# A change to a kernel

A Trainium2 kernel in raw Bass. Each change is traced through the code before it is run; then its result is given, and at the end why.

## The inputs

From the reference program:

~~~python
kernel_name = 'mk_xattn_ffn_d2_seqx_r8_9b742b'
~~~

The reference program's inputs, by name, type and shape:

~~~text
x: float32 [128, 64, 128]
ctx_1024: float32 [128, 64, 128]
mask_SxS2_ik0: int32 [64, 64]
mask_Bx1x1xS2_if1: int32 [128, 1, 1, 64]
L0_xattn_Wq: float32 [128, 128]
L0_xattn_bq: float32 [128]
L0_xattn_Wk: float32 [128, 128]
L0_xattn_bk: float32 [128]
L0_xattn_Wv: float32 [128, 128]
L0_xattn_bv: float32 [128]
L0_xattn_Wo: float32 [128, 128]
L0_xattn_bo: float32 [128]
L0_ffn_Wr: float32 [8, 128]
L0_ffn_Wqkv: float32 [8, 128, 384]
L0_ffn_Wo: float32 [8, 128, 128]
L1_xattn_sa_wq: float32 [128, 128]
L1_xattn_sa_bq: float32 [128]
L1_xattn_sa_wk: float32 [128, 128]
L1_xattn_sa_bk: float32 [128]
L1_xattn_sa_wv: float32 [128, 128]
L1_xattn_sa_bv: float32 [128]
L1_xattn_sa_wo: float32 [128, 128]
L1_xattn_sa_bo: float32 [128]
L1_xattn_ca_wq: float32 [128, 128]
L1_xattn_ca_bq: float32 [128]
L1_xattn_ca_wk: float32 [128, 128]
L1_xattn_ca_bk: float32 [128]
L1_xattn_ca_wv: float32 [128, 128]
L1_xattn_ca_bv: float32 [128]
L1_xattn_ca_wo: float32 [128, 128]
L1_xattn_ca_bo: float32 [128]
L1_xattn_ff_w1: float32 [128, 512]
L1_xattn_ff_b1: float32 [512]
L1_xattn_ff_w2: float32 [512, 128]
L1_xattn_ff_b2: float32 [128]
L1_xattn_g1: float32 [128]
L1_xattn_b1: float32 [128]
L1_xattn_g2: float32 [128]
L1_xattn_b2: float32 [128]
L1_xattn_g3: float32 [128]
L1_xattn_b3: float32 [128]
L1_ffn_router_w: float32 [16, 128]
L1_ffn_bias: float32 [16]
L1_ffn_gate_w: float32 [16, 128, 128]
L1_ffn_up_w: float32 [16, 128, 128]
L1_ffn_down_w: float32 [16, 128, 128]
L1_ffn_sh_gate_w: float32 [128, 256]
L1_ffn_sh_up_w: float32 [128, 256]
L1_ffn_sh_down_w: float32 [256, 128]
~~~

## The kernel

This version passes the check below. Parts that the changes do not touch are left out, as marked.

~~~python
from contextlib import ExitStack
import numpy as np
import concourse.bass as bass
from concourse import mybir
F32 = mybir.dt.float32
BF16 = mybir.dt.bfloat16
I32 = mybir.dt.int32
F32R = mybir.dt.float32r
ALU = mybir.AluOpType
ACT = mybir.ActivationFunctionType
AX = mybir.AxisListType
P = 128
D = 128
S = 64
BATCH = 128
H = 16
DH = D // H
TILES = 4
GB = 2 * TILES
TOK = TILES * P
NG = BATCH // GB
# ... lines 22 to 48 left out
def attention_phase(nc, ps, C, x_res, y_res, x_in, ctx_in, q_mask, key_mask, a, ahead=()):
# ... lines 50 to 53 left out
    with ExitStack() as ctx:
        def sb(name, shape, dt=F32):
            return ctx.enter_context(nc.sbuf_tensor(f"{name}{a}", shape, dt))
        sem = ctx.enter_context(Signals(nc, f"a{a}_"))
# ... lines 58 to 61 left out
        ident, headmask = C["ident"], C["headmask"]
# ... lines 63 to 72 left out
        veps = sb("veps", [P, TILES])
        rstd = sb("rstd", [P, TILES])
# ... lines 75 to 78 left out
        on = sb("on", [P, 2, 2, D])
# ... lines 80 to 119 left out
        var_eps = sem("var_eps")
        rstd_done = sem("rstd_done")
# ... lines 122 to 154 left out
        passed = sem("passed")
        block = ctx.enter_context(nc.Block())
        @block.sync
        def _(sp):
            def loads(g, s):
# ... lines 160 to 166 left out
                if a == 2:
                    km = key_mask[bass.ds(g * GB, GB), :]
                    sp.dma_start(kmi[0:64, s], km.partition_broadcast(64)).then_inc(m_loaded[s], 16)
# ... lines 170 to 173 left out
            if cross:
                loads(0, 0)
                loads(1, 1)
                for buffer, array, loaded_ahead in ahead:
                    sp.dma_start(buffer, array).then_inc(loaded_ahead, 16)
                with sp.Fori(0, NG // 2 - 1) as i:
                    for s in (0, 1):
                        sp.wait_ge(prep_ready, nth(i * 2 + s, NP, nr("cT")))
                        sp.sem_inc(passed, 1)
                        if a == 2:
                            sp.wait_ge(kmask_bias, nth(i * 2 + s))
                            sp.sem_inc(passed, 1)
                        loads(i * 2 + (s + 2), s)
        @block.gpsimd
        def _(pool):
            def rows_of(g):
                return tiles_of(x_res if a == 0 else y_res, g)
            def inputs_of(g, s, first):
                if pre_norm:
                    pool.wait_ge(var_eps, nth(g))
                    nc.gpsimd.tensor_tensor(rstd[:, :], veps[:, :], C["mhalf"][:, 0:TILES], ALU.pow
                                            ).then_inc(rstd_done, 1)
                else:
                    if not first:
                        pool.wait_ge(prep_ready, nth(g - 2, NP, nr("xT")))
                        pool.sem_inc(passed, 1)
                    nc.gpsimd.tensor_copy(xn[:, s], rows_of(g)).then_inc(xn_ready, 1)
            def with_bias(g, s, first):
# ... lines 202 to 205 left out
                if a == 1 or not first:
                    pool.sem_inc(passed, 1)
                nc.gpsimd.tensor_tensor(xb[:, s], xn[:, s] if a == 1 else rows_of(g), across(bo, TILES), ALU.add
                                        ).then_inc(xb_ready, 1)
            def spread_keys(g, s):
                pool.wait_ge(prep_copied, nth(g, NP, nr("k")))
                pool.sem_inc(passed, 1)
# ... lines 213 to 216 left out
            def finish(g, m):
                if post_norm:
# ... lines 219 to 222 left out
                    nc.gpsimd.tensor_tensor(zg2[:, m], z2[:, m], across(gam, 2), ALU.mult).then_inc(zg_done, 1)
                    pool.wait_ge(zg_done, nth(g, 2, m))
                    pool.sem_inc(passed, 1)
# ... lines 226 to 240 left out
            def prep(g, s):
                inputs_of(g, s, True)
                spread_keys(g, s)
                with_bias(g, s, True)
            pipelined(pool, NG, prep, step)
        @block.scalar
        def _(act):
            def copy_round(g, n, out):
                act.wait_ge(prep_ready, nth(g, NP, n))
                nc.scalar.copy(out, PREP).then_inc(prep_copied, 1)
# ... lines 251 to 291 left out
            def prep(g, s):
                for v in range(UNITS):
                    prep_slot(g, s, v)
# ... lines 295 to 312 left out
        def _(dve):
            def norm_stats(g, s):
# ... lines 315 to 322 left out
                dve.sem_inc(passed, 1)
# ... lines 324 to 327 left out
                nc.vector.tensor_scalar(veps[:, :], mv[:, :, 1], EPS, None, ALU.add).then_inc(var_eps, 1)
            def norm_apply(g, s):
                if not pre_norm:
                    return
                dve.wait_ge(rstd_done, nth(g))
# ... lines 333 to 336 left out
            def key_mask_of_next(g, s):
# ... lines 338 to 340 left out
                nc.vector.tensor_scalar(kmb[:, s], kmi[:, s], 0.0, NEG, ALU.is_equal, ALU.mult).then_inc(kmask_bias, 1)
# ... lines 342 to 368 left out
            def spread_key(g, s, j):
                if j == min(spread_by_dve):
                    dve.wait_ge(prep_copied, nth(g, NP, nr("k")))
                    dve.sem_inc(passed, 1)
# ... lines 373 to 390 left out
            def residual(g, s, m):
# ... lines 392 to 396 left out
                if not post_norm:
                    nc.vector.tensor_tensor(tiles_of(x_res, g, 2 * m, 2), pr, xs, ALU.add).then_inc(resid_done, 1)
                    return
                nc.vector.tensor_tensor(t1[:, m], pr, xs, ALU.add).then_inc(resid_done, 1)
# ... lines 401 to 405 left out
                dve.sem_inc(passed, 1)
# ... lines 407 to 409 left out
            def normalise(g, m):
# ... lines 411 to 413 left out
                nc.vector.tensor_scalar(se2[:, m], sd2[:, m], EPS, None, ALU.add).then_inc(std2_eps, 1)
# ... lines 415 to 421 left out
            def prep(g, s):
                norm_stats(g, s)
                key_mask_of_next(g, s)
                norm_apply(g, s)
                for j in spread_by_dve:
                    spread_key(g, s, j)
                copy_q(g, s)
# ... lines 429 to 472 left out
        def _(pe):
# ... lines 474 to 503 left out
            def scores(g, s, u):
                t, w = u // 2, u % 2
                if u == 0:
                    pe.wait_ge(prep_copied, nth(g, NP, nr("q")))
                    pe.sem_inc(passed, 1)
                    pe.wait_ge(act_spread, (g + 1) * len(spread_by_act))
                    pe.sem_inc(passed, 1)
                    pe.wait_ge(dve_spread, (g + 1) * len(spread_by_dve))
                    pe.sem_inc(passed, 1)
                    pe.wait_ge(pool_spread, g + 1)
                    pe.sem_inc(passed, 1)
# ... lines 515 to 530 left out
            def weigh(g, s, u, first):
                t, w = u // 2, u % 2
                m = t // 2
                if u % 4 == 0 and not (first and m == 0):
                    pe.wait_ge(onT_copied, g * 2 + (m - 1))
                if u == 0:
                    pe.wait_ge(prep_copied, (g + 1) * NP)
                pe.wait_ge(e_ready, nth(g, UNITS, u))
                for c in range(4):
                    for bb in (0, 1):
                        r = w ^ bb
                        col = ((t % 2) * H + r * HH + 2 * c) * 16
                        last = nc.tensor.matmul(OB[m][64 * bb:64 * bb + 64, col:col + 32],
                                                ex[:, u % 2, c, bb * S:(bb + 1) * S],
                                                vblk[:, s, 2 * t + bb, 4 * r + c, :], start=True, stop=True)
                if u % 4 == 3:
                    last.then_inc(o_ready, 1)
# ... lines 548 to 560 left out
            def prep(g, s):
                for v in range(UNITS):
                    prep_slot(g, s, v, True)
# ... lines 564 to 606 left out
def nth(g, n=1, k=0):
    return g * n + (k + 1)
def tiles_of(t, g, k=0, n=TILES):
    return t[:, bass.ds(g * TILES + k, n), :]
def across(row, n):
    return row.unsqueeze(1).broadcast_to((P, n, D))
def relu_phase(nc, ps, C, x_res, y_res, ahead):
    F = 4
    with ExitStack() as ctx:
        def sb(name, shape, dt=F32):
            return ctx.enter_context(nc.sbuf_tensor("ff_" + name, shape, dt))
        sem = ctx.enter_context(Signals(nc, "ff_"))
# ... lines 619 to 622 left out
        yT = sb("yT", [P, 2, TOK])
# ... lines 624 to 636 left out
        XB = [ps[:, i, :] for i in (6, 7)]
        yn_ready = sem("yn_ready")
        yb_ready = sem("yb_ready")
        yT_ready = sem("yT_ready")
        yT_copied = sem("yT_copied")
# ... lines 642 to 649 left out
        rstd_done = sem("rstd_done")
# ... lines 651 to 654 left out
        passed = sem("passed")
        block = ctx.enter_context(nc.Block())
        @block.sync
        def _(sp):
            for buffer, array, loaded_ahead in ahead:
                sp.dma_start(buffer, array).then_inc(loaded_ahead, 16)
        @block.gpsimd
        def _(pool):
            def prep(g, s):
                nc.gpsimd.tensor_tensor(yb[:, s], tiles_of(y_res, g), across(C["ff2b"], TILES), ALU.add
                                        ).then_inc(yb_ready, 1)
            def step(g, s, first, more):
                pool.wait_ge(moments, nth(g))
                nc.gpsimd.tensor_tensor(sd[:, :], mv[:, :, 1], C["half"][:, 0:TILES], ALU.pow).then_inc(std_done, 1)
# ... lines 669 to 671 left out
                nc.gpsimd.tensor_tensor(zg[:, :, :], z[:, :, :], across(C["g3"], TILES), ALU.mult).then_inc(zg_done, 1)
                pool.wait_ge(zg_done, nth(g))
                pool.sem_inc(passed, 1)
                if not first:
                    pool.wait_ge(x_done, g)
                    pool.sem_inc(passed, 1)
                nc.gpsimd.tensor_tensor(zb[:, s], zg[:, :, :], across(C["b3"], TILES), ALU.add).then_inc(zb_done, 1)
            pipelined(pool, NG, prep, step)
        @block.scalar
        def _(act):
            def copy_rows(g, s):
                nc.scalar.copy(yn[:, s], tiles_of(y_res, g)).then_inc(yn_ready, 1)
            def copy_yT(g, s):
                act.wait_ge(yT_ready, nth(g))
                nc.scalar.copy(yT[:, s], XB[s]).then_inc(yT_copied, 1)
            def prep(g, s):
                copy_rows(g, s)
                copy_yT(g, s)
# ... lines 690 to 701 left out
        def _(pe):
            def prep(g, s):
                pe.wait_ge(yn_ready, nth(g))
                for t in range(TILES):
                    last = nc.tensor.transpose(XB[s][:, t * P:(t + 1) * P], yn[:, s, t, :], C["ident"])
                last.then_inc(yT_ready, 1)
            def step(g, s, first, more):
                pe.wait_ge(yT_copied, nth(g))
                for c in range(F):
                    nc.tensor.matmul(HB[c], w1[:, c], yT[:, s], start=True, stop=True).then_inc(h_ready, 1)
# ... lines 712 to 724 left out
        def _(dve):
            def add_to_x(g, s):
                dve.wait_ge(zb_done, nth(g))
                xs = tiles_of(x_res, g)
                nc.vector.tensor_tensor(xs, zb[:, s], xs, ALU.add).then_inc(x_done, 1)
            def step(g, s, first, more):
# ... lines 731 to 741 left out
                dve.sem_inc(passed, 1)
# ... lines 743 to 748 left out
                nc.vector.tensor_scalar(se[:, :], sd[:, :], EPS, None, ALU.add).then_inc(std_eps, 1)
                dve.wait_ge(std_eps, nth(g))
                nc.vector.reciprocal(rs[:, :], se[:, :]).then_inc(rstd_done, 1)
                dve.wait_ge(rstd_done, nth(g))
                for t in range(TILES):
                    last = nc.vector.tensor_scalar(z[:, t, :], t1[:, t, :], mv[:, t, 0:1], rs[:, t:t + 1],
                                                   ALU.subtract, ALU.mult)
                last.then_inc(z_done, 1)
                if not more:
                    add_to_x(g, s)
            pipelined(dve, NG, lambda g, s: None, step)
# ... lines 760 to 766 stand in the diff
        sem = ctx.enter_context(Signals(nc, "moe_"))
        gate_hi = sb("gate_hi", [P, K, D], F32R)
        gate_lo = sb("gate_lo", [P, K, D], F32R)
        up_hi = sb("up_hi", [P, K, D], F32R)
        up_lo = sb("up_lo", [P, K, D], F32R)
        x_hi = sb("x_hi", [P, 2, TOK], F32R)
        x_lo = sb("x_lo", [P, 2, TOK], F32R)
        xn = sb("xn", [P, 2, TILES, D])
        xnT = sb("xnT", [P, 2, TOK])
        stats = sb("stats", [P, TILES, 6])
        mv = sb("mv", [P, TILES, 2])
# ... lines 778 to 787 stand in the diff
        score = sb("score", [P, TE])
        biased = sb("biased", [P, TE])
        hi2 = sb("hi2", [P, TE // 2])
        lo2 = sb("lo2", [P, TE // 2])
        top = sb("top", [P, TILES * 4])
        mid = sb("mid", [P, TILES * 4])
# ... lines 794 to 803 left out
        kept = sb("kept", [P, TE])
        masked = sb("masked", [P, TE])
        egt = sb("egt", [P, TILES, E, E])
        eeq = sb("eeq", [P, TILES, E, E])
        rank = sb("rank", [P, TE])
        w = sb("w", [P, TE])
# ... lines 810 to 821 stand in the diff
        x_split = sem("x_split")
        stats_done = sem("stats_done")
        moments = sem("moments")
        var_eps = sem("var_eps")
        rstd_done = sem("rstd_done")
        xn_ready = sem("xn_ready")
        xT_ready = sem("xT_ready")
        xT_copied = sem("xT_copied")
        logits_ready = sem("logits_ready")
# ... lines 831 to 844 stand in the diff
            return t[:, :].rearrange("p (t e) -> p t e", e=E).unsqueeze(3).broadcast_to((P, TILES, E, E))
        def all_others(t):
            return t[:, :].rearrange("p (t e) -> p t e", e=E).unsqueeze(2).broadcast_to((P, TILES, E, E))
        def by_tile(t):
            return t[:, :, :, :].rearrange("p t e j -> p t (e j)")
        def before(g, n):
# ... lines 851 to 878 stand in the diff
                pool.wait_ge(routing, before(g, 22))
                nc.gpsimd.tensor_tensor(by_tile(egt), by_tile(egt), by_tile(eeq), ALU.add).then_inc(routing, 1)
            def split_weights():
                for i in range(K // CH):
                    part = slice(i * CH, (i + 1) * CH)
                    pool.wait_ge(w_high, i + 1)
# ... lines 885 to 919 stand in the diff
            def copy_xT(g, s):
                act.wait_ge(xT_ready, nth(g))
                nc.scalar.copy(x_hi[:, s], XB).then_inc(x_high, 1)
                nc.scalar.copy(xnT[:, s], XB).then_inc(xT_copied, 1)
            def route_exp(g, s):
                act.wait_ge(logits_ready, nth(g))
                nc.scalar.activation(ex[:, :], RB, ACT.Exp, scale=-1.0).then_inc(exp_done, 1)
            def high_weights():
                for i in range(K // CH):
                    part = slice(i * CH, (i + 1) * CH)
# ... lines 930 to 962 stand in the diff
            def make_xT(g, s):
                pe.wait_ge(xn_ready, nth(g))
                for t in range(TILES):
                    last = nc.tensor.transpose(XB[:, t * P:(t + 1) * P], xn[:, s, t, :], C["ident"])
                last.then_inc(xT_ready, 1)
            def logits(g, s):
                pe.wait_ge(xT_copied, nth(g))
                for t in range(TILES):
# ... lines 971 to 996 stand in the diff
                return nc.tensor.matmul(out, hi, x, start=False, stop=True)
            def step(g, s, first, more):
                pe.wait_ge(x_split, nth(g))
                for k in range(K):
# ... lines 1001 to 1022 stand in the diff
            V = nc.vector
            def norm_stats(g, s):
                for t in range(TILES):
                    last = V.bn_stats(stats[:, t, :], tiles_of(x_res, g, t, 1))
                last.then_inc(stats_done, 1)
                dve.wait_ge(stats_done, g + 1)
                dve.sem_inc(passed, 1)
# ... lines 1030 to 1033 left out
                V.tensor_scalar(veps[:, :], mv[:, :, 1], EPS, None, ALU.add).then_inc(var_eps, 1)
            def norm_apply(g, s):
                dve.wait_ge(rstd_done, nth(g))
                for t in range(TILES):
                    last = V.tensor_scalar(xn[:, s, t:t + 1, :], tiles_of(x_res, g, t, 1), mv[:, t, 0:1],
# ... lines 1039 to 1046 left out
            def route(g, s, parts):
# ... lines 1048 to 1052 left out
                t16 = lambda t: t[:, :].rearrange("p (t e) -> p t e", e=E)
                spread = lambda t: t[:, :].unsqueeze(2).broadcast_to((P, TG, 4))
                glow = C["glowmask"].rearrange("p (g j) -> p g j", j=4).unsqueeze(1).broadcast_to((P, TILES, 4, 4))
                if 0 in parts:
                    dve.wait_ge(exp_done, nth(g))
                    V.tensor_scalar(one_ex[:, :], ex[:, :], 1.0, None, ALU.add).then_inc(routing, 1)
# ... lines 1059 to 1061 left out
                    V.tensor_tensor(biased[:, :], score[:, :], C["rbias"], ALU.add).then_inc(routing, 1)
# ... lines 1063 to 1073 left out
                if 2 in parts:
# ... lines 1075 to 1077 left out
                    V.tensor_tensor(gsc[:, :], top[:, :], sec[:, :], ALU.add).then_inc(routing, 1)
# ... lines 1079 to 1082 left out
                if 3 in parts:
                    dve.wait_ge(routing, before(g, 12))
                    V.tensor_tensor(ge4(gtie), ge4(geq), glow, ALU.mult).then_inc(routing, 1)
                    dve.wait_ge(routing, before(g, 13))
                    V.tensor_tensor(gall[:, :], ggt[:, :], gtie[:, :], ALU.add).then_inc(routing, 1)
                    dve.wait_ge(routing, before(g, 14))
                    V.tensor_reduce(grank[:, :], groups_of(gall), AX.X, ALU.add).then_inc(routing, 1)
                    dve.wait_ge(routing, before(g, 15))
                    V.tensor_scalar(gin[:, :], grank[:, :], 2.0, None, ALU.is_lt).then_inc(routing, 1)
                if 4 in parts:
                    dve.wait_ge(routing, before(g, 16))
                    V.tensor_scalar(gout[:, :], gin[:, :], -1.0, None, ALU.add).then_inc(routing, 1)
                    dve.wait_ge(routing, before(g, 17))
                    V.tensor_tensor(groups_of(kept), groups_of(biased), spread(gin), ALU.mult).then_inc(routing, 1)
                    dve.wait_ge(routing, before(g, 18))
                    V.tensor_tensor(groups_of(masked), groups_of(kept), spread(gout), ALU.add).then_inc(routing, 1)
# ... lines 1099 to 1103 left out
                if 6 in parts:
                    dve.wait_ge(routing, before(g, 23))
                    V.tensor_reduce(rank[:, :], egt[:, :, :, :].rearrange("p t e j -> p (t e) j"), AX.X,
                                    ALU.add).then_inc(routing, 1)
                    dve.wait_ge(routing, before(g, 24))
                    V.scalar_tensor_tensor(w[:, :], rank[:, :], 4.0, score[:, :], ALU.is_lt,
                                           ALU.mult).then_inc(routing, 1)
                    dve.wait_ge(routing, before(g, 25))
                    V.tensor_reduce(wsum[:, :], t16(w), AX.X, ALU.add).then_inc(routing, 1)
                if 7 in parts:
                    dve.wait_ge(routing, before(g, 26))
                    V.tensor_scalar(wsume[:, :], wsum[:, :], 1e-20, None, ALU.add).then_inc(routing, 1)
# ... lines 1116 to 1122 stand in the diff
                norm_apply(g, s)
# ... lines 1124 to 1172 stand in the diff
    GT = 8
    NB = 2 * GT
    N = BATCH // NB
    ASCALE = float(D) ** -0.5
    with ExitStack() as ctx:
        def sb(name, shape, dt=F32):
            return ctx.enter_context(nc.sbuf_tensor("ch_" + name, shape, dt))
        sem = ctx.enter_context(Signals(nc, "ch_"))
# ... lines 1181 to 1183 left out
        veps = sb("veps", [P, GT])
        rstd = sb("rstd", [P, GT])
# ... lines 1186 to 1230 left out
        var_eps = sem("var_eps")
        rstd_done = sem("rstd_done")
# ... lines 1233 to 1267 left out
        passed = sem("passed")
        block = ctx.enter_context(nc.Block())
        @block.gpsimd
        def _(pool):
            def prep(g, s):
                pool.wait_ge(var_eps, nth(g))
                nc.gpsimd.tensor_tensor(rstd[:, :], veps[:, :], C["mhalf"][:, :], ALU.pow).then_inc(rstd_done, 1)
            two_halves(pool, N, prep, lambda g, s, more: prep(g + 1, 1 - s) if more else None)
        @block.tensor
        def _(pe):
            def transpose4(out, tiles4, width=P):
                for n, t in enumerate(tiles4):
                    last = nc.tensor.transpose(out[0:width, n * P:(n + 1) * P], t, C["ident"])
# ... lines 1281 to 1296 left out
            def make_token_rows(g, s):
                pe.wait_ge(choosing, (g + 1) * NC)
                pe.wait_ge(prep_copied, g * NP + 2)
                pe.sem_inc(passed, 1)
                transpose4(prep_bank(3), [slot[:, r * S:(r + 1) * S] for r in range(4)], S).then_inc(prep_ready, 1)
                pe.wait_ge(prep_copied, g * NP + 3)
                pe.sem_inc(passed, 1)
# ... lines 1304 to 1332 left out
            def prep(g, s):
                make_xT(g, s)
                make_logits(g, s)
                make_token_rows(g, s)
                make_gathered(g, s)
                make_trig(g, s)
                make_pickT(g, s)
# ... lines 1340 to 1417 left out
            pe.wait_ge(w_loaded, 32)
            pipelined(pe, N, prep, step)
        @block.scalar
        def _(act):
# ... lines 1422 to 1428 left out
            def prep_exp(g, s):
                act.wait_ge(prep_ready, nth(g, NP, 2))
                A.activation(ex[:, :], prep_bank(2)[:, 0:4 * S], ACT.Exp, scale=-1.0).then_inc(prep_copied, 1)
# ... lines 1432 to 1457 left out
            def prep(g, s):
                prep_front(g, s)
                prep_exp(g, s)
                prep_token_rows(g, s)
                prep_gathered(g, s)
                prep_trig(g, s)
                prep_pickT(g, s)
# ... lines 1465 to 1469 left out
            def copy_qkT(g, h):
                act.wait_ge(qkT_ready, nth(g, 2, h))
                A.copy(qT[:, h], bank(4 + 6 * h))
                A.copy(kT[:, h], bank(5 + 6 * h)).then_inc(qkT_copied, 1)
            def exps(g, h):
                act.wait_ge(shifted, nth(g, 2, h))
                A.activation(pe_[:, h], dif[:, h], ACT.Exp, scale=ASCALE).then_inc(e_ready, 1)
            def copy4(g, h, ready, out, n, copied):
                act.wait_ge(ready, nth(g, 2, h))
                A.copy(out.rearrange("p e n -> p (e n)"), bank(n)).then_inc(copied, 1)
# ... lines 1480 to 1518 left out
        def _(dve):
            V = nc.vector
            def norm(g, s):
# ... lines 1522 to 1525 left out
                dve.sem_inc(passed, 1)
# ... lines 1527 to 1530 left out
                V.tensor_scalar(veps[:, :], mv[:, :, 1], EPS, None, ALU.add).then_inc(var_eps, 1)
                dve.wait_ge(rstd_done, nth(g))
# ... lines 1533 to 1537 left out
            def choose(g, s, part):
                by_r = lambda t: t[:, :].rearrange("p (r k) -> p r k", k=S)
                wide = lambda t: t.unsqueeze(2).broadcast_to((P, 4, S))
                if part == 0:
                    dve.wait_ge(prep_copied, nth(g, NP, 2))
                    V.tensor_scalar(ex1[:, :], ex[:, :], 1.0, None, ALU.add).then_inc(choosing, 1)
# ... lines 1544 to 1546 left out
                    dve.sem_inc(passed, 1)
# ... lines 1548 to 1550 left out
                if part == 1:
# ... lines 1552 to 1556 left out
                    V.tensor_reduce(ngt[:, :], by_r(gt), AX.X, ALU.add).then_inc(choosing, 1)
                if part == 2:
                    dve.wait_ge(choosing, nth(g, NC, 5))
                    V.tensor_tensor_scan(ceq[:, :], C["resetmask"], eq[:, :], 0.0, ALU.mult, ALU.add).then_inc(choosing, 1)
                    dve.wait_ge(choosing, nth(g, NC, 6))
                    V.tensor_tensor(by_r(tot), by_r(ceq), wide(ngt[:, :]), ALU.add).then_inc(choosing, 1)
                    dve.wait_ge(choosing, nth(g, NC, 7))
                    V.scalar_tensor_tensor(tied[:, :], tot[:, :], float(KC), eq[:, :], ALU.is_le, ALU.mult).then_inc(choosing, 1)
                if part == 3:
                    dve.wait_ge(choosing, nth(g, NC, 8))
                    V.tensor_tensor(chosen[:, :], tied[:, :], gt[:, :], ALU.add).then_inc(choosing, 1)
                    dve.wait_ge(choosing, nth(g, NC, 9))
                    V.tensor_tensor_scan(count[:, :], C["resetmask"], chosen[:, :], 0.0, ALU.mult, ALU.add).then_inc(choosing, 1)
                    dve.wait_ge(choosing, nth(g, NC, 10))
                    V.tensor_tensor(slot[:, :], count[:, :], chosen[:, :], ALU.mult).then_inc(choosing, 1)
# ... lines 1572 to 1585 left out
            def prep(g, s):
                norm(g, s)
                for part in range(4):
                    choose(g, s, part)
                make_pick(g, s)
            def rotate(g, s, h):
# ... lines 1592 to 1595 left out
                V.tensor_tensor(rot1[:, h], qkv[:, es, 0:2, 0:64], cos2, ALU.mult).then_inc(rotated1, 1)
                V.tensor_tensor(rot2[:, h, :, :, 0:32], qkv[:, es, 0:2, 32:64], sins[0], ALU.mult)
                V.tensor_tensor(rot2[:, h, :, :, 32:64], qkv[:, es, 0:2, 0:32], sins[1], ALU.mult).then_inc(rotated2, 1)
                dve.wait_ge(rotated1, nth(g, 2, h))
                dve.wait_ge(rotated2, nth(g, 2, h))
                V.tensor_tensor(qkv[:, es, 0:2, 0:64], rot1[:, h], rot2[:, h], ALU.add).then_inc(rotated, 1)
            def shift(g, h):
                dve.wait_ge(s_ready, nth(g, 2, h))
                V.tensor_tensor(sm[:, h], bank(12 + h).rearrange("p (e n) -> p e n", n=P),
                                C["negmask"].unsqueeze(1).broadcast_to((P, 4, P)), ALU.add).then_inc(s_masked, 1)
# ... lines 1606 to 1610 left out
            def normalise(g, h):
                dve.wait_ge(e_ready, nth(g, 2, h))
                V.tensor_reduce(sums[:, h], pe_[:, h], AX.X, ALU.add).then_inc(sum_done, 1)
# ... lines 1614 to 1651 left out
def setup_phase(nc, ps, C, pack_in, q_mask, pack, work):
    with ExitStack() as ctx:
        sem = ctx.enter_context(Signals(nc, "setup_"))
# ... lines 1655 to 1664 left out
        def _(sp):
            sp.dma_start(pack[:, :], pack_in).then_inc(pack_loaded, 16)
            for r in (0, 1):
                sp.dma_start(work["qmi"][64 * r:64 * r + 64, :], q_mask).then_inc(qmask_loaded, 16)
        @block.tensor
        def _(pe):
# ... lines 1671 to 1674 left out
        def _(dve):
# ... lines 1676 to 1683 left out
            for b in (0, 1):
                nc.vector.tensor_copy(C["identb"][:, S * b:S * b + S], C["ident"][0:S, 0:S]).then_inc(consts_set, 1)
            dve.wait_ge(qmask_loaded, 32)
            nc.vector.tensor_scalar(C["qmask"][:, :], work["qmi"][:, :], 0.0, NEG, ALU.is_equal, ALU.mult
                                    ).then_inc(qbias_done, 1)
            dve.wait_ge(qbias_done, 1)
            nc.vector.tensor_reduce(work["any"][:, 0:1], C["qmask"][:, :], AX.X, ALU.max).then_inc(qany_done, 1)
            dve.wait_ge(qany_done, 1)
            nc.vector.tensor_scalar(work["any"][:, 1:2], work["any"][:, 0:1], 0.0, SCALE, ALU.is_equal, ALU.mult
                                    ).then_inc(qany_done, 1)
            dve.wait_ge(qany_done, 2)
            nc.vector.tensor_scalar(work["diag"][0:64, :], C["ident"][0:64, 0:64], work["any"][0:64, 1:2], None, ALU.mult
# ... lines 1696 to 1702 stand in the diff
        ps = ctx.enter_context(nc.psum_tensor("ps", [P, 8, 512], F32))
        pack = sb("pack", [P, PACK])
        x_res = sb("x_res", [P, NG * TILES, D])
        C = {"pack": pack}
        for n, (at, w) in COLS.items():
            C[n] = pack[:, at:at + w]
        C["identb"] = sb("identb", [S, P], BF16)
        C["oneb"] = sb("oneb", [P, P], BF16)
        C["mhalf"] = sb("mhalf", [P, 8])
        C["half"] = sb("half", [P, 8])
        C["qmask"] = sb("qmask", [P, S], BF16)
        C["qscale"] = sb("qscale", [P, S])
        work = {"qmi": sb("qmi", [P, S], I32), "ones": sb("ones", [P, P]), "any": sb("qany", [P, 2]),
                "diag": sb("qdiag", [P, S])}
        setup_phase(nc, ps, C, pack_in, q_mask, pack, work)
        with ExitStack() as early:
            wqkv = early.enter_context(nc.sbuf_tensor("wqkv", [P, 8, 3 * D], F32))
            woe = early.enter_context(nc.sbuf_tensor("woe", [P, 8, D], F32))
            chosen_w_loaded = ctx.enter_context(nc.semaphore("chosen_w_loaded"))
            attention_phase(nc, ps, C, x_res, None, x_in, ctx_in, q_mask, key_mask, 0,
                            [(wqkv[:, :, :], wqkv_in, chosen_w_loaded), (woe[:, :, :], woe_in, chosen_w_loaded)])
            choice_phase(nc, ps, C, x_res, wqkv, woe, chosen_w_loaded)
        y_res = sb("y_res", [P, NG * TILES, D])
        attention_phase(nc, ps, C, x_res, y_res, x_in, ctx_in, q_mask, key_mask, 1)
        attention_phase(nc, ps, C, x_res, y_res, x_in, ctx_in, q_mask, key_mask, 2)
        gate, up, down = (sb(n, [P, K, D]) for n in ("gate", "up", "down"))
        w_loaded = [ctx.enter_context(nc.semaphore(f"w_loaded{i}")) for i in range(K // CH)]
# ... lines 1730 to 1736 stand in the diff
    a = {k: np.ascontiguousarray(v) for k, v in inputs.items()}
    pack = np.zeros((P, PACK), np.float32)
    def put(name, v, off=0):
        v = np.asarray(v, np.float32)
        v = v.reshape(v.shape[0], -1)
        at = COLS[name][0] + off
# ... lines 1743 to 1745 left out
    for i, (w, b, flip) in enumerate(attn):
# ... lines 1747 to 1751 left out
        put(f"a{i}", np.broadcast_to(a[b.format("o")], (P, D)), 4 * D)
# ... lines 1753 to 1771 left out
    put("rbias", np.broadcast_to(np.tile(a["L1_ffn_bias"], TILES), (P, 64)))
    put("lowmask", np.broadcast_to(np.tril(np.ones((16, 16)), -1).reshape(1, -1), (P, 256)))
    put("glowmask", np.broadcast_to(np.tril(np.ones((4, 4)), -1).reshape(1, -1), (P, 16)))
    def experts(name, shared):
        return np.concatenate([shared, a["L1_ffn_" + name]]).transpose(1, 0, 2).copy()
    arrays = {
        "x": a["x"].reshape(-1, D), "ctx": a["ctx_1024"].reshape(-1, D), "q_mask": a["mask_SxS2_ik0"],
        "key_mask": a["mask_Bx1x1xS2_if1"].reshape(BATCH, S), "pack": pack,
        "wqkv": a["L0_ffn_Wqkv"].transpose(1, 0, 2).copy(), "woe": a["L0_ffn_Wo"].transpose(1, 0, 2).copy(),
        "gate": experts("gate_w", a["L1_ffn_sh_gate_w"].reshape(D, 2, D).transpose(1, 0, 2)),
        "up": experts("up_w", a["L1_ffn_sh_up_w"].reshape(D, 2, D).transpose(1, 0, 2)),
        "down": experts("down_w", a["L1_ffn_sh_down_w"].reshape(2, D, D)),
    }
# ... lines 1785 to 1790 stand in the diff
~~~

## The check

Each version is built for the chip and then run in the instruction-level simulator with its race detector on. The run must end, and the outputs must be finite and agree with the reference within bounds. A version can fail by a data race, a semaphore race, a deadlock, NaN or inf, wrong values, a read of memory that it has not written, or a refusal by the build. The simulator fills memory that was never written with NaN and refuses most reads of bytes that still belong to an earlier tile.

## Change 1, to the kernel above

~~~diff
--- before.py
+++ after.py
@@ -760,7 +760,7 @@
 E, SH = 16, 2
 K = E + SH
 CH = 3
-def experts_phase(nc, ps, C, x_res, gate, up, down, w_loaded, out):
+def experts_phase(nc, ps, C, x_res, y_res, gate, up, down, w_loaded, comb_dram, out):
     with ExitStack() as ctx:
         def sb(name, shape, dt=F32):
             return ctx.enter_context(nc.sbuf_tensor("moe_" + name, shape, dt))
@@ -778,10 +778,11 @@
         veps = sb("veps", [P, TILES])
         rstd = sb("rstd", [P, TILES])
         sg = sb("sg", [P, 2, TOK])
+        wsg = sb("wsg", [P, 2, TOK])
         act_ = sb("act", [P, 3, TOK])
+        yT = sb("yT", [P, TOK])
         acc = sb("acc", [P, 2, TILES, D])
-        OTHERS = (5, 7, 9, 12)
-        part = sb("part", [P, len(OTHERS), TILES, D])
+        wide_w = y_res[:, :, :].rearrange("p (e t) d -> p e (t d)", e=E)
         TE = TILES * E
         ex = sb("ex", [P, TE])
         one_ex = sb("one_ex", [P, TE])
@@ -810,12 +811,14 @@
         wsum = sb("wsum", [P, TILES])
         wsume = sb("wsume", [P, TILES])
         winv = sb("winv", [P, TILES])
-        comb = sb("comb", [P, 2, TILES, E])
+        comb = sb("comb", [P, TE])
+        combT = sb("combT", [TE, P])
         GB_ = [ps[:, i, :] for i in (0, 1)]
         UB = [ps[:, i, :] for i in (2, 3)]
         YB = [ps[:, i, :] for i in (4, 5)]
         XB = ps[:, 6, :]
         RB = ps[:, 7, 0:TE]
+        CB = ps[0:TE, 7, 0:P]
         w_high = sem("w_high")
         w_split = sem("w_split")
         x_high = sem("x_high")
@@ -831,14 +834,18 @@
         exp_done = sem("exp_done")
         NR = 29
         routing = sem("routing")
-        comb_ready = sem("comb_ready")
+        combT_ready = sem("combT_ready")
+        combT_copied = sem("combT_copied")
+        comb_kept = sem("comb_kept")
+        wide_loaded = [sem(f"wide_loaded{e}_") for e in range(E)]
         g_ready = sem("g_ready")
         u_ready = sem("u_ready")
         silu_done = sem("silu_done")
+        weighed = sem("weighed")
         act_ready = sem("act_ready")
+        yT_ready = sem("yT_ready")
+        yT_copied = sem("yT_copied")
         y_ready = sem("y_ready")
-        acc_done = sem("acc_done")
-        part_added = sem("part_added")
         totals = sem("totals")
         stored = [sem(f"stored{s}_") for s in (0, 1)]
         def one_by_one(t):
@@ -851,28 +858,45 @@
             return nth(g, NR, n - 1)
         passed = sem("passed")
         block = ctx.enter_context(nc.Block())
+        LAG = 3
+        COPY_Y, TURN_Y, ADD_Y = LAG, LAG + 3, LAG + 4
         @block.sync
         def _(sp):
+            def spread_weights(g, more):
+                sp.wait_ge(combT_copied, nth(g))
+                for t in range(TILES):
+                    sp.dma_start(comb_dram[:, t * P:(t + 1) * P], combT[t * E:(t + 1) * E, :]).then_inc(comb_kept, 16)
+                sp.wait_ge(comb_kept, nth(g) * 16 * TILES)
+                for e in range(E):
+                    if more:
+                        sp.wait_ge(weighed, (g - 1) * E + (e + 1))
+                    sp.dma_start(wide_w[:, e, :], comb_dram[e:e + 1, :].partition_broadcast(P)
+                                 ).then_inc(wide_loaded[e], 16)
+            def store(g, s):
+                sp.wait_ge(totals, nth(g))
+                sp.dma_start(out[bass.ds(g * TOK, TOK), :].rearrange("(t p) d -> p t d", p=P), acc[:, s]
+                             ).then_inc(stored[s], 16)
             for s in (0, 1):
                 sp.sem_inc(stored[s], 1)
-            with sp.Fori(0, NG // 2) as i:
+            spread_weights(0, False)
+            spread_weights(1, True)
+            with sp.Fori(0, NG // 2 - 1) as i:
                 for s in (0, 1):
-                    g = i * 2 + s
-                    sp.wait_ge(totals, nth(g))
-                    sp.dma_start(out[bass.ds(g * TOK, TOK), :].rearrange("(t p) d -> p t d", p=P), acc[:, s]
-                                 ).then_inc(stored[s], 16)
+                    store(i * 2 + s, s)
+                    spread_weights(i * 2 + (s + 2), True)
+            for s in (0, 1):
+                store(NG - 2 + s, s)
             for s in (0, 1):
                 sp.wait_ge(stored[s], 16 * (NG // 2) + 1)
         @block.gpsimd
         def _(pool):
-            def prep(g, s):
-                pool.wait_ge(var_eps, nth(g))
-                nc.gpsimd.tensor_tensor(rstd[:, :], veps[:, :], C["mhalf"][:, 0:TILES], ALU.pow).then_inc(rstd_done, 1)
-                low_rows(g, s)
             def low_rows(g, s):
                 pool.wait_ge(x_high, nth(g))
                 pool.wait_ge(xT_copied, nth(g))
                 nc.gpsimd.tensor_tensor(x_lo[:, s], xnT[:, s], x_hi[:, s], ALU.subtract).then_inc(x_split, 1)
+            def scale_rows(g):
+                pool.wait_ge(var_eps, nth(g))
+                nc.gpsimd.tensor_tensor(rstd[:, :], veps[:, :], C["mhalf"][:, 0:TILES], ALU.pow).then_inc(rstd_done, 1)
             def rank_experts(g):
                 pool.wait_ge(routing, before(g, 21))
                 nc.gpsimd.tensor_tensor(by_tile(eeq), by_tile(eeq), C["lowmask"].unsqueeze(1).broadcast_to((P, TILES, E * E)), ALU.mult).then_inc(routing, 1)
@@ -885,35 +909,28 @@
                     nc.gpsimd.tensor_tensor(gate_lo[:, part], gate[:, part], gate_hi[:, part], ALU.subtract)
                     nc.gpsimd.tensor_tensor(up_lo[:, part], up[:, part], up_hi[:, part], ALU.subtract
                                             ).then_inc(w_split, 1)
-            def add_part(g, j):
-                if j > 1:
-                    pool.wait_ge(part_added, nth(g, len(OTHERS) - 1, j - 2))
-                pool.wait_ge(acc_done, nth(g, K - 1, OTHERS[j] - SH + 1))
-                nc.gpsimd.tensor_tensor(part[:, 0], part[:, 0], part[:, j], ALU.add).then_inc(part_added, 1)
-            def total(g, s):
-                pool.wait_ge(part_added, (g + 1) * (len(OTHERS) - 1))
-                pool.wait_ge(acc_done, (g + 1) * (K - 1))
-                nc.gpsimd.tensor_tensor(acc[:, s], acc[:, s], part[:, 0], ALU.add).then_inc(totals, 1)
+            def weigh(g, e):
+                k = e + SH
+                pool.wait_ge(silu_done, nth(g, K, k))
+                pool.wait_ge(wide_loaded[e], nth(g) * 16)
+                if e >= 2:
+                    pool.wait_ge(act_ready, nth(g, K, k - 2))
+                nc.gpsimd.tensor_tensor(wsg[:, e % 2], sg[:, k % 2], wide_w[:, e, :], ALU.mult).then_inc(weighed, 1)
             def first_prep(g, s):
-                prep(g, s)
+                scale_rows(g)
+                low_rows(g, s)
                 split_weights()
                 rank_experts(g)
             def step(g, s, first, more):
-                if more:
-                    pool.wait_ge(var_eps, nth(g + 1))
-                    nc.gpsimd.tensor_tensor(rstd[:, :], veps[:, :], C["mhalf"][:, 0:TILES], ALU.pow
-                                            ).then_inc(rstd_done, 1)
-                if not first:
-                    total(g - 1, 1 - s)
-                if more:
-                    low_rows(g + 1, 1 - s)
-                add_part(g, 1)
-                if more:
-                    rank_experts(g + 1)
-                add_part(g, 2)
-                add_part(g, 3)
-                if not more:
-                    total(g, s)
+                for k in range(K):
+                    if k >= SH:
+                        weigh(g, k - SH)
+                    if more and k == 1:
+                        scale_rows(g + 1)
+                    if more and k == 4:
+                        low_rows(g + 1, 1 - s)
+                    if more and k == 11:
+                        rank_experts(g + 1)
             pipelined(pool, NG, first_prep, step)
         @block.scalar
         def _(act):
@@ -930,33 +947,39 @@
                     act.wait_ge(w_loaded[i], 48)
                     nc.scalar.copy(gate_hi[:, part], gate[:, part])
                     nc.scalar.copy(up_hi[:, part], up[:, part]).then_inc(w_high, 1)
+            def copy_combT(g, first):
+                act.wait_ge(combT_ready, nth(g))
+                if not first:
+                    act.wait_ge(comb_kept, g * 16 * TILES)
+                nc.scalar.copy(combT[:, :], CB).then_inc(combT_copied, 1)
+            def copy_yT(g, s):
+                act.wait_ge(yT_ready, nth(g))
+                nc.scalar.copy(yT[:, :], YB[s]).then_inc(yT_copied, 1)
             def prep(g, s):
                 copy_xT(g, s)
                 high_weights()
                 route_exp(g, s)
-            def weigh_expert(g, s, j, first):
-                k = OTHERS[j]
-                n = k - SH + 1
-                if j == 0:
-                    act.wait_ge(routing, nth(g, NR, NR - 1))
-                    if not first:
-                        act.wait_ge(totals, g)
-                act.wait_ge(y_ready, nth(g, K - 1, n))
-                act.wait_ge(acc_done, nth(g, K - 1, n - 1))
-                for t in range(TILES):
-                    last = nc.scalar.activation(part[:, j, t], YB[k % 2][:, t * D:(t + 1) * D], ACT.Copy,
-                                                scale=comb[:, s, t, k - SH:k - SH + 1])
-                last.then_inc(acc_done, 1)
+                copy_combT(g, True)
             def step(g, s, first, more):
                 for k in range(K):
                     act.wait_ge(g_ready, nth(g, K, k))
+                    if k >= SH + 2:
+                        act.wait_ge(weighed, nth(g, E, k - 2 - SH))
+                    elif k >= 2:
+                        act.wait_ge(act_ready, nth(g, K, k - 2))
+                    elif not first:
+                        act.wait_ge(weighed, g * E + (k - 1))
                     nc.scalar.activation(sg[:, k % 2], GB_[k % 2], ACT.Silu).then_inc(silu_done, 1)
-                    if k - 3 in OTHERS:
-                        weigh_expert(g, s, OTHERS.index(k - 3), first)
-                    if more and k == 3:
+                    if not first and k == COPY_Y:
+                        copy_yT(g - 1, 1 - s)
+                    if more and k == 4:
                         copy_xT(g + 1, 1 - s)
                     if more and k == 5:
                         route_exp(g + 1, 1 - s)
+                    if more and k == 15:
+                        copy_combT(g + 1, False)
+                if not more:
+                    copy_yT(g, s)
             pipelined(act, NG, prep, step)
         @block.tensor
         def _(pe):
@@ -971,26 +994,26 @@
                     last = nc.tensor.matmul(RB[:, t * E:(t + 1) * E], xnT[:, s, t * P:(t + 1) * P], C["router"],
                                             start=True, stop=True)
                 last.then_inc(logits_ready, 1)
+            def turn_weights(g):
+                pe.wait_ge(routing, nth(g, NR, NR - 1))
+                nc.tensor.transpose(CB, comb[:, :], C["ident"]).then_inc(combT_ready, 1)
             def prep(g, s):
                 make_xT(g, s)
                 logits(g, s)
-            def down_proj(g, k, first):
+                turn_weights(g)
+            def down_proj(g, s, k, first):
                 pe.wait_ge(act_ready, nth(g, K, k))
-                if k >= SH:
-                    if k >= SH + 1:
-                        pe.wait_ge(acc_done, nth(g, K - 1, k - SH - 1))
-                    for t in range(TILES):
-                        last = nc.tensor.matmul(YB[k % 2][:, t * D:(t + 1) * D], act_[:, k % 3, t * P:(t + 1) * P],
-                                                down[:, k, :], start=True, stop=True)
-                    last.then_inc(y_ready, 1)
-                elif k == SH - 1:
-                    if not first:
-                        pe.wait_ge(acc_done, g * (K - 1))
-                    for t in range(TILES):
-                        for j in range(SH):
-                            last = nc.tensor.matmul(YB[1][:, t * D:(t + 1) * D], act_[:, j, t * P:(t + 1) * P],
-                                                    down[:, j, :], start=(j == 0), stop=(j == SH - 1))
-                    last.then_inc(y_ready, 1)
+                if k == 0 and not first:
+                    pe.wait_ge(yT_copied, g - 1)
+                    pe.sem_inc(passed, 1)
+                last = nc.tensor.matmul(YB[s], down[:, k, :], act_[:, k % 3], start=k == 0, stop=k == K - 1)
+                if k == K - 1:
+                    last.then_inc(yT_ready, 1)
+            def turn_sum(g):
+                pe.wait_ge(yT_copied, nth(g))
+                for t in range(TILES):
+                    last = nc.tensor.transpose(XB[:, t * P:(t + 1) * P], yT[:, t * P:(t + 1) * P], C["ident"])
+                last.then_inc(y_ready, 1)
             def product(out, hi, lo, x, y):
                 nc.tensor.matmul(out, hi, y, start=True, stop=False)
                 nc.tensor.matmul(out, lo, x, start=False, stop=False)
@@ -1001,22 +1024,34 @@
                     if first and k % CH == 0:
                         pe.wait_ge(w_split, k // CH + 1)
                     if k >= 2:
+                        pe.wait_ge(silu_done, nth(g, K, k - 2))
+                    elif not first:
+                        pe.wait_ge(silu_done, g * K + (k - 1))
+                    product(GB_[k % 2], gate_hi[:, k], gate_lo[:, k], x_hi[:, s], x_lo[:, s]).then_inc(g_ready, 1)
+                    if k >= 2:
                         pe.wait_ge(act_ready, nth(g, K, k - 2))
                     elif not first:
                         pe.wait_ge(act_ready, g * K + (k - 1))
-                    product(GB_[k % 2], gate_hi[:, k], gate_lo[:, k], x_hi[:, s], x_lo[:, s]).then_inc(g_ready, 1)
                     product(UB[k % 2], up_hi[:, k], up_lo[:, k], x_hi[:, s], x_lo[:, s]).then_inc(u_ready, 1)
-                    if k >= 2:
-                        down_proj(g, k - 2, first)
+                    if k >= LAG - 1:
+                        down_proj(g, s, k - (LAG - 1), first and k - (LAG - 1) == 0)
                     elif not first:
-                        down_proj(g - 1, K - 2 + k, False)
+                        down_proj(g - 1, 1 - s, K - (LAG - 1) + k, False)
                     if more and k == 3:
+                        if not first:
+                            pe.wait_ge(totals, g - 1)
+                            pe.sem_inc(passed, 1)
                         make_xT(g + 1, 1 - s)
                     if more and k == 5:
                         logits(g + 1, 1 - s)
+                    if not first and k == TURN_Y:
+                        turn_sum(g - 1)
+                    if more and k == 15:
+                        turn_weights(g + 1)
                 if not more:
-                    down_proj(g, K - 2, False)
-                    down_proj(g, K - 1, False)
+                    for k in range(K - (LAG - 1), K):
+                        down_proj(g, s, k, False)
+                    turn_sum(g)
             pipelined(pe, NG, prep, step)
         @block.vector
         def _(dve):
@@ -1116,7 +1151,7 @@
                     dve.wait_ge(routing, before(g, 27))
                     V.reciprocal(winv[:, :], wsume[:, :]).then_inc(routing, 1)
                     dve.wait_ge(routing, before(g, 28))
-                    V.scalar_tensor_tensor(comb[:, s], t16(w), 2.5, winv[:, :].unsqueeze(2).broadcast_to((P, TILES, E)), ALU.mult,
+                    V.scalar_tensor_tensor(t16(comb), t16(w), 2.5, winv[:, :].unsqueeze(2).broadcast_to((P, TILES, E)), ALU.mult,
                                            ALU.mult).then_inc(routing, 1)
             def prep(g, s):
                 norm_stats(g, s)
@@ -1124,49 +1159,32 @@
                 route(g, s, range(8))
             def product(g, k, first):
                 dve.wait_ge(u_ready, nth(g, K, k))
-                dve.wait_ge(silu_done, nth(g, K, k))
-                if k >= SH + 3:
-                    dve.wait_ge(y_ready, nth(g, K - 1, k - SH - 2))
-                elif k >= 3:
-                    dve.wait_ge(y_ready, nth(g, K - 1, 0))
-                elif not first:
-                    dve.wait_ge(y_ready, g * (K - 1) + (k - 2))
-                V.tensor_tensor(act_[:, k % 3], UB[k % 2], sg[:, k % 2], ALU.mult).then_inc(act_ready, 1)
-            def accumulate(g, s, k):
-                if k < SH - 1 or k in OTHERS:
-                    return
-                n = k - SH + 1
-                dve.wait_ge(y_ready, nth(g, K - 1, n))
-                y = YB[k % 2].rearrange("p (t d) -> p t d", d=D)
-                if n == 0:
-                    dve.wait_ge(stored[s], g * 8 + (1 - 8 * s))
-                    V.tensor_tensor(acc[:, s], y, tiles_of(x_res, g), ALU.add).then_inc(acc_done, 1)
-                    return
-                dve.wait_ge(acc_done, nth(g, K - 1, n - 1))
-                if n == 1:
-                    dve.wait_ge(routing, nth(g, NR, NR - 1))
-                for t in range(TILES):
-                    last = V.scalar_tensor_tensor(acc[:, s, t], y[:, t], comb[:, s, t, k - SH:k - SH + 1], acc[:, s, t],
-                                                  ALU.mult, ALU.add)
-                last.then_inc(acc_done, 1)
-            ROUTE_SLOTS = (6, 7, 8, 9, 10, 11, 14, 16)
+                if k < SH:
+                    dve.wait_ge(silu_done, nth(g, K, k))
+                else:
+                    dve.wait_ge(weighed, nth(g, E, k - SH))
+                V.tensor_tensor(act_[:, k % 3], UB[k % 2], sg[:, k % 2] if k < SH else wsg[:, k % 2], ALU.mult
+                                ).then_inc(act_ready, 1)
+            def add_up(g, s):
+                dve.wait_ge(y_ready, nth(g))
+                dve.wait_ge(stored[s], g * 8 + (1 - 8 * s))
+                V.tensor_tensor(acc[:, s], XB.rearrange("p (t d) -> p t d", d=D), tiles_of(x_res, g), ALU.add
+                                ).then_inc(totals, 1)
+            ROUTE_SLOTS = (6, 7, 8, 8, 9, 10, 13, 14)
             def step(g, s, first, more):
                 for k in range(K):
-                    if k >= 3:
-                        accumulate(g, s, k - 3)
-                    elif not first:
-                        accumulate(g - 1, 1 - s, K - 3 + k)
                     product(g, k, first)
                     if more and k == 0:
                         norm_stats(g + 1, 1 - s)
-                    if more and k == 2:
+                    if more and k == 1:
                         norm_apply(g + 1, 1 - s)
+                    if not first and k == ADD_Y:
+                        add_up(g - 1, 1 - s)
                     for part, at in enumerate(ROUTE_SLOTS):
                         if more and k == at:
                             route(g + 1, 1 - s, [part])
                 if not more:
-                    for k in range(K - 3, K):
-                        accumulate(g, s, k)
+                    add_up(g, s)
             pipelined(dve, NG, prep, step)
 def choice_phase(nc, ps, C, x_res, wqkv, woe, w_loaded):
     E, KC = 8, 8
@@ -1696,7 +1714,7 @@
                                     ).then_inc(qscale_diag, 1)
             dve.wait_ge(qscale_ready, 1)
             nc.vector.tensor_copy(C["qscale"][:, :], ps[:, 1, 0:64]).then_inc(qscale_copied, 1)
-def build(nc, x_in, ctx_in, q_mask, key_mask, pack_in, wqkv_in, woe_in, gate_in, up_in, down_in, out):
+def build(nc, x_in, ctx_in, q_mask, key_mask, pack_in, wqkv_in, woe_in, gate_in, up_in, down_in, comb_dram, out):
     with ExitStack() as ctx:
         def sb(name, shape, dt=F32):
             return ctx.enter_context(nc.sbuf_tensor(name, shape, dt))
@@ -1730,7 +1748,7 @@
         relu_phase(nc, ps, C, x_res, y_res,
                    [(buffer[:, i * CH:(i + 1) * CH, :], array[:, i * CH:(i + 1) * CH, :], w_loaded[i])
                     for i in range(K // CH) for buffer, array in ((gate, gate_in), (up, up_in), (down, down_in))])
-        experts_phase(nc, ps, C, x_res, gate, up, down, w_loaded, out)
+        experts_phase(nc, ps, C, x_res, y_res, gate, up, down, w_loaded, comb_dram, out)
 def kernel(**inputs):
     import concourse.bacc as bacc
     from concourse.bass_utils import run_bass_kernel_spmd
@@ -1785,6 +1803,7 @@
     nc = bacc.Bacc("TRN2", target_bir_lowering=False, num_devices=1)
     args = [nc.dram_tensor("in_" + n, v.shape, mybir.dt.from_np(v.dtype), kind="ExternalInput").ap() for n, v in arrays.items()]
     out = nc.dram_tensor("out", (BATCH * S, D), F32, kind="ExternalOutput").ap()
-    build(nc, *args, out)
+    comb_dram = nc.dram_tensor("comb_rows", (16, TOK), F32, kind="Internal").ap()
+    build(nc, *args, comb_dram, out)
     r = run_bass_kernel_spmd(nc, [{"in_" + n: v for n, v in arrays.items()}], core_ids=[0])
     return r.results[0]["out"].reshape(BATCH, S, D)
~~~

### Trace

1. Hunks in order.
 - Signature: `y_res` and `comb_dram` come in.
 - Buffers: `wsg`, `yT`, `combT` added, `comb` is now [P,64], `part` gone, `wide_w` is a view of `y_res`.
 - PSUM: `CB` = partitions 0-63 of bank 7, beside `RB`.
 - Semaphores: `combT_ready`, `combT_copied`, `comb_kept`, 16 `wide_loaded`, `weighed`, `yT_ready`, `yT_copied` replace `comb_ready`, `acc_done`, `part_added`.
 - SP: `spread_weights` and `store`.
 - Pool: `weigh`, with new slots for `scale_rows`, `low_rows`, `rank_experts`.
 - ACT: `copy_combT`, `copy_yT`, new silu waits.
 - PE: `turn_weights`, an 18-matmul sum into `YB[s]`, `turn_sum`, split G/U waits.
 - DVE: `product` reads `wsg`, `add_up` replaces `accumulate`, route slots move.
 - Build and host: an internal DRAM tensor (16, 512).

2. Shapes. `y_res` is [P,64,128], so `wide_w` is [P,16,512]. The transpose of `comb` gives `combT[t*16+e, p]`. The four stores put it at `comb_dram[e, t*128+p]`, the token order of `xnT`. The matmul gives `down_k.T @ act`, [D,512] fp32, one 2 KiB bank. `turn_sum` restores rows as `(t d)`. Experts k=0,1 stay unweighted. The values are right.

3. Space and operands. Added per partition: 4096+2048+512 bytes. Removed: 8192 from `part` and 256 from `comb`. The total falls. Pool touches only SBUF in `weigh`. How `partition_broadcast` shapes a [1,512] row against `wide_w[:, e, :]` is not visible in the printed lines; the passing code uses it on a [GB,S] slice.

4. Is `sg` overwritten early? Silu k=2,3 wait `act_ready` of k-2, whose DVE product read it. From k=4 the wait is `weighed` nth(g,16,k-4). At k=0 of a later group the value is 16g-1, meaning e=14 of g-1; at k=1 it is 16g, e=15. These are the right readers.

5. Is `wsg` guarded at e=0,1, which have no `act_ready` wait? `weigh(g,0)` waits `silu_done(g,2)`, and that silu waited `act_ready` >= 18g+1, beyond product (g-1,17). For e=1 the value is 18g+2. The indirect path covers both.

6. `act_[:, k % 3]` lost its `y_ready` waits. Its old reader is `down_proj(k-3)`, issued at PE slot k-1, ahead of U(k). The Trainium skill's TensorE page says matmuls complete in program order, so `dve.wait_ge(u_ready, nth(g, K, k))` covers it. At group change 18%3=0 and (g-1,15) ran at slot 17.

7. Banks 0-3. G(k) waits silu k-2, U(k) waits product k-2. At k=0 both values are 18g-1, the k=16 event of g-1. Exact.

8. Banks 4,5. The first matmul of group g waits `yT_copied` >= g-1, which is group g-2 in the same bank. `start` only at k=0 clears that bank alone, and the other group's sum is in the other bank. `yT` is rewritten only after `yT_ready(g-1)`, which follows `turn_sum(g-2)` on PE.

9. Bank 6. In step g, slot 3 waits `totals` >= g-1 before `make_xT(g+1)`. ACT copies at slot 4; `logits` at slot 5 waits `xT_copied`; `turn_sum(g-1)` follows at slot 6; `add_up` is at DVE slot 7. On the last step, `turn_sum(15)` follows `act_ready(15,17)`, after `add_up(14)`.

10. Bank 7. `CB` is written after routing, which needed `exp_done`, so `RB` was read. The next `logits` waits an ACT copy that follows `copy_combT` in ACT's FIFO. `comb` is rewritten at DVE slot 14 of the next step, past its transpose.

11. Deadlock? DVE slot 1 `norm_apply` needs Pool `scale_rows` at slot 1, which needs only slot-0 stats. Part 5 at DVE slot 10 precedes Pool ranking at slot 11; part 6 waits at 13. Part 7 at 14 precedes PE and ACT slot 15. Pool's `weigh(2)` precedes `low_rows` and needs silu 4, which precedes ACT's `copy_xT`. SP order is store(g-1), spread(g+1), store(g); `totals(g-1)` comes at slot 7 and `combT_copied(g+1)` at slot 15. `stored` values are 8g+1 and 8g-7, correct. No cycle.

12. `combT` reuse: `act.wait_ge(comb_kept, g * 16 * TILES)` called with g+1 gives 64(g+1), all four stores of group g. SP's read-after-write in DRAM waits the same full count. `wide_w[e]` reuse waits `weighed(g-1,e)`.

13. What guards `comb_dram` itself when `spread_weights(g+1)` overwrites all 16 rows? Take g=0. The 16 row loads of spread(0) are issued with no completion wait on SP. Spread(1) then waits only `sp.wait_ge(combT_copied, nth(g))`, value 2, before its four writes. SP performs no wait on `wide_loaded`; only Pool does, in `weigh`.

14. Can `combT_copied` = 2 carry those completions? ACT at slot 15 has passed `weighed` nth(0,16,11)=12. PE's transpose waits routing, finished by DVE at slot 14 after `weighed` for e=12, count 13. Pool ranking at slot 11 follows e=9. So loads 0..12 are known to be finished, and loads 13, 14 and 15 are not. `weigh(0,13)` and later need not have happened.

15. Does the shared SP queue order them? The Trainium skill's DMA page says nothing orders DMAs across the 16 engines, and that completion is not FIFO per issuing engine. Its promise that an earlier descriptor has finished reading holds within one queue of one engine. A row broadcast and a 16-row store need not split over engines alike. In time the loads were issued long before, so stale values are unlikely, but no wait closes the pair. The interposed `store(g-1)` waits `totals`, from slot 7, which adds nothing for e>=13. The same gap recurs for each later group.

16. End of block: Pool waits every `wide_loaded`, SP waits both `stored`. No leftover DMA.

17. Weighing: arithmetic, PSUM, semaphore counts and progress hold. The one open pair is the DRAM write of spread(g+1) against the reads of rows 13-15 by spread(g), first met at spread(1). It is unordered on every schedule, though it counts as a failure only if same-queue DMAs are not taken as ordered. The forecast is a data race on `comb_dram`, with a pass as the close alternative.

Verdict before the run: it fails with a data race (chance of passing: 45 in 100).

### Result

The version failed with a data race.

~~~text
RaceCondition: Single-core race (core 0)
WRITE(comb_rows) without proper synchronization with prior op READ(comb_rows) that updates moe_wide_loaded13_ to 16, but this WRITE only waited on moe_wide_loaded13_ >= 0 since its last clear or decrement (96 increments before that are not counted). Both are SDMA packets (numbered per (queue, engine) ring, over the whole run, in the order their producers registered them): prior is packets on HWDGE queue of SP (qSPDynamicHW) engines 0,1,2,3,4,5,6,7,8,9,10,11,12,13,14,15 (#136 on engine 0); current is packets on HWDGE queue of SP (qSPDynamicHW) engines 0,1,2,3,4,5,6,7,8,9,10,11,12,13,14,15 (#139 [cut]
Prior Instruction I-7999 :  SP DMACopy out=[dt.float32@y_res_set+6656:[[8192, 128], [1, 512]]] in=[dt.float32@comb_rows_set+6656:[[0, 128], [1, 512]]] queue=qSPDynamicHW mode=Copy oob_is_err=True cce_op=AluOpType.bypass single_packet=False ant_dge_precooked=True  update:S[moe_wide_loaded13_]+=16
Current Instruction I-8003 :  SP DMACopy wait:S[moe_combT_copied]>=2 out=[dt.float32@comb_rows_set:[[512, 16], [1, 128]]] in=[dt.float32@moe_combT_set:[[128, 16], [1, 128]]] queue=qSPDynamicHW mode=Copy oob_is_err=True cce_op=AluOpType.bypass single_packet=False ant_dge_precooked=True  update:S[moe_comb_kept]+=16
~~~

## Trying a fix

Steps 13 to 15 found it: `I-7999` reads row 13 (offset 6656 = 13*512), `I-8003` is the first store of `spread_weights(1, True)`, and `moe_wide_loaded13_` is waited only to 0. The message is cut after #139. SP must await every row load before the stores.

~~~diff
--- before.py
+++ after.py
@@ -865,4 +865,7 @@
             def spread_weights(g, more):
                 sp.wait_ge(combT_copied, nth(g))
+                if more:
+                    for e in range(E):
+                        sp.wait_ge(wide_loaded[e], g * 16)
                 for t in range(TILES):
                     sp.dma_start(comb_dram[:, t * P:(t + 1) * P], combT[t * E:(t + 1) * E, :]).then_inc(comb_kept, 16)
~~~

Before the stores of group g, each `wide_loaded[e]` must reach 16g, the full count of its g loads, so all reads of the old rows have ended. The next increment is issued by SP after this wait, so the count is safe. Those loads wait only on `weighed` of group g-2, so no cycle appears. No memory is added. A second fault that the first hid is the main risk; a pass is expected. Chance of passing: 86 in 100.

The patched version passed the check.

The run confirms that the wait closes the race and adds no deadlock; the patched version was not run on a chip. It is a cure. Existing waits already reached loads 0 to 12, as step 14 shows, so only waits 13 to 15 add order. "Those loads wait only on `weighed`" is false: they also follow SP's `comb_kept` wait, and group 0's have no `weighed` wait.

## Why change 1 failed

The Trainium skill's DMA page decides it: nothing orders DMAs across the 16 engines, and only the full semaphore count shows completion. Before the change the weights stayed in SBUF, with no DRAM rows to protect. The message shows the broadcast of one row on all 16 engines. Its reads of that row cannot all share one ring with the write to it, so a chip is unprotected too: a late read would take the next group's weights.

The trace in hindsight. Steps 13 and 14 decided it and hold: no SP wait on `wide_loaded`, and "loads 0..12 are known to be finished, and loads 13, 14 and 15 are not". The doubt in step 17 over DMAs on the same queue is settled: within one ring a later write does come after an earlier read, but nothing is ordered across engines, over which the packets of one DMA may be spread.

The result also settles step 3's open question on `partition_broadcast`: the row is read with a step of 0 over 128 partitions. Step 15's "stale values are unlikely" rests on a guess about timing. Step 1 is wrong to put `CB` "beside `RB`": `CB = ps[0:TE, 7, 0:P]` overlaps `RB = ps[:, 7, 0:TE]` in columns 0 to 63 of partitions 0 to 63, and only the order that step 10 traces keeps the two apart. The trace named no second fault, and the patched version showed none.

To carry over. When a change makes a DMA overwrite bytes that earlier DMAs read, check that it waits for the full completion count of each of those reads, directly or through other waits, unless the read and the write of the same bytes lie in one ring. Where the readers signal separate semaphores, work out which of them the existing waits reach.
